# A change to a kernel

A Trainium2 kernel in raw Bass. Each change is traced through the code before it is run; then its result is given, and at the end why.

## The kernel

This version passes the check below. Parts that the changes do not touch are left out, as marked.

~~~python
from contextlib import ExitStack
import concourse.bass as bass
import numpy as np
from concourse import mybir
ALU = mybir.AluOpType
ACT = mybir.ActivationFunctionType
AX = mybir.AxisListType
F32 = mybir.dt.float32
F32R = mybir.dt.float32r
F16 = mybir.dt.float16
I16 = mybir.dt.int16
U16 = mybir.dt.uint16
RMAX = bass.bass_isa.ReduceOp.max
B, T, H, NH, HD, I = 4, 1024, 512, 16, 32, 1536
N = B * T
NT = N // 128
OT = I // 128
CC = H // 128
NCH = N // 512
MAGIC = 12582912.0
QMAX = 32767.0
SCALE = float(np.float32(1.0) / np.sqrt(np.float32(HD)))
NU = B * NH // 2
NPAIR = NU // 2
LEAD = 4
class Program:
    def __init__(self, nc, ctx):
        self.nc, self.ctx = nc, ctx
        self.q = {e: [] for e in ("pe", "act", "dve", "pool", "sp")}
        self.sems, self.count = {}, {}
        self.seen = {e: {} for e in self.q}
    def sem(self, name):
        if name not in self.sems:
            self.sems[name] = self.ctx.enter_context(self.nc.semaphore(name))
            self.count[name] = 0
        return self.sems[name]
    def wait(self, eng, waits):
        for t in waits:
            if t is None:
                continue
            name, value = t
            if self.seen[eng].get(name, 0) >= value:
                continue
            self.seen[eng][name] = value
            s = self.sems[name]
            self.q[eng].append(lambda e, s=s, value=value: e.wait_ge(s, value))
    def op(self, eng, fn, waits, sig=True):
        self.wait(eng, waits)
        if not sig:
            self.q[eng].append(fn)
            return None
        name = "s_" + eng
        s = self.sem(name)
        self.count[name] += 1
        self.q[eng].append(lambda e: fn(e).then_inc(s, 1))
        return (name, self.count[name])
    def dma(self, key, out, in_, *waits, eng="sp"):
        self.wait(eng, waits)
        s = self.sem("d_" + key)
        self.count["d_" + key] += 16
        self.q[eng].append(lambda e: e.dma_start(out, in_).then_inc(s, 16))
        return ("d_" + key, self.count["d_" + key])
    def barrier(self):
        now = [(n, v) for n, v in self.count.items()]
        for e in self.q:
            self.wait(e, now)
    def mm(self, o, l, r, start, stop, *w, sig=False, skip=False):
        return self.op("pe", lambda e: e.matmul(o, l, r, start=start, stop=stop, skip_group_check=skip), w, sig)
    def tr(self, o, i, ident, *w, sig=False):
        return self.op("pe", lambda e: e.transpose(o, i, ident), w, sig)
    def act(self, o, i, f, *w, scale=1.0, bias=0.0):
        return self.op("act", lambda e: e.activation(o, i, f, bias=bias, scale=scale), w)
    def tt(self, eng, o, a, b, op, *w, sig=True):
        return self.op(eng, lambda e: e.tensor_tensor(o, a, b, op), w, sig)
    def ts(self, eng, o, a, s1, s2, op0, op1, *w, sig=True):
        if op1 is None:
            return self.op(eng, lambda e: e.tensor_scalar(o, a, s1, None, op0), w, sig)
        return self.op(eng, lambda e: e.tensor_scalar(o, a, s1, s2, op0, op1), w, sig)
    def stt(self, o, a, s, b, op0, op1, *w):
        return self.op("dve", lambda e: e.scalar_tensor_tensor(o, a, s, b, op0, op1), w)
    def maxabs(self, o, i, *w):
        return self.op("dve", lambda e: e.tensor_reduce(o, i, AX.X, ALU.max, apply_absolute_value=True), w)
    def rowmax(self, o, i, *w):
        return self.op("dve", lambda e: e.tensor_reduce(o, i, AX.X, ALU.max), w)
    def rowmin(self, o, i, *w):
        return self.op("dve", lambda e: e.tensor_reduce(o, i, AX.X, ALU.min), w)
    def product_max(self, o, a, b, acc, *w):
        return self.op("dve", lambda e: e.tensor_tensor_reduce(out=o, in0=a, in1=b, scale=1.0, scalar=0.0, op0=ALU.mult,
                                                               op1=ALU.max, accum_out=acc), w)
    def recip(self, o, i, *w):
        return self.op("dve", lambda e: e.reciprocal(o, i), w)
    def copy(self, eng, o, i, *w):
        return self.op(eng, lambda e: e.tensor_copy(o, i), w)
    def fill(self, eng, o, v, *w):
        return self.op(eng, lambda e: e.memset(o, v), w)
class Arena:
    def __init__(self, nc):
        self.nc, self.at, self.end = nc, (nc.sbuf_base + 63) // 64 * 64, nc.sbuf_usable_end // 64 * 64
    def __call__(self, name, shape, dt):
        size = int(np.prod(shape[1:])) * {F32: 4, F32R: 4, F16: 2, I16: 2, U16: 2}[dt]
        t = self.nc.alloc_sbuf_tensor_at(name, shape, dt, offset=self.at)
        self.at += (size + 63) // 64 * 64
        assert self.at <= self.end, (name, self.at, self.end)
        return t
def flamingo_block_kernel(nc, x, ctx_in, gx, gf, wg, wu, wd, cos_d, sin_d, id_d, bias_d, out):
    with ExitStack() as ctx:
        P = Program(nc, ctx)
        A = Arena(nc)
# ... lines 109 to 111 left out
        def _(e):
            for f in P.q["sp"]:
                f(e)
        @block.tensor
        def _(e):
            for f in P.q["pe"]:
                f(e)
        @block.vector
        def _(e):
            for f in P.q["dve"]:
                f(e)
        @block.scalar
        def _(e):
            for f in P.q["act"]:
                f(e)
        @block.gpsimd
        def _(e):
            for f in P.q["pool"]:
                f(e)
def build(nc, ctx, P, A, x, ctx_in, gx, gf, wg, wu, wd, cos_d, sin_d, id_d, bias_d, out):
    x2_d = nc.dram_tensor("x2_scratch", (N, H), F32).ap()
    gate_d = nc.dram_tensor("gate_scratch", (OT, 128, N), F32).ap()
    up_d = nc.dram_tensor("up_scratch", (OT, 128, N), F32).ap()
    wt_d = [[nc.dram_tensor(f"wt{m}{j}_scratch", (128, OT, H), F16).ap() for j in range(2)] for m in range(3)]
# ... lines 136 to 138 left out
    out_rows = out.rearrange("b t c -> (b t) c")
    x2r = x2_d.rearrange("(b i p) c -> b p i c", b=B, p=128)
    quad = [ctx.enter_context(nc.psum_tensor(f"quad{i}", [128, 1024], F32)) for i in range(4)]
    slotb = quad[0:2]
    score = [quad[2][:, 0:512], quad[2][:, 512:1024]]
    odb = [quad[3][:, 0:512], quad[3][:, 512:1024]]
    ident = A("ident", [128, 128], F32)
    gg = A("gg", [128, 2], F32)
    tg = A("tg", [128, 2], F32)
    half = A("half", [128, 8], F32)
    mv1 = A("mv1", [128, NT, 2], F32)
# ... lines 150 to 158 left out
    mxg = A("mxg", [128, 48], F32)
    start_of_phase = A.at
    t_id = P.dma("id", ident[:, :], id_d)
    P.dma("g", gg[:, 0:1], gx.rearrange("(a n) -> a n", a=1).to_broadcast([128, 1]))
    t_g = P.dma("g", gg[:, 1:2], gf.rearrange("(a n) -> a n", a=1).to_broadcast([128, 1]))
    t_tg = P.act(tg[:, :], gg[:, :], ACT.Tanh, t_g)
    t_half = P.fill("pool", half[:, :], -0.5)
    NXL, NWL, NWQ, NP = 4, 4, 3, 3
    cos = A("cos", [128, 8, HD], F32)
    sin = A("sin", [128, 8, HD], F32)
    biasf = A("biasf", [32, T], F32)
    biasr = A("biasr", [32, T], F32R)
    ones = A("ones", [128, HD], F32)
    xg = [A(f"xg{i}", [128, 8, 128], F32) for i in range(4)]
    cg = [A(f"cg{i}", [128, 8, 128], F32) for i in range(4)]
    xn = A("xn", [128, 8, 128], F32)
    t1 = [A(f"t1{i}", [128, 8, 128], F32) for i in range(2)]
    t2 = A("t2", [128, 8, 128], F32)
    hi = [A(f"hi{i}", [128, T], F32R) for i in range(2)]
    lo = [A(f"lo{i}", [128, T], F32R) for i in range(2)]
    QA = [A(f"QA{i}", [128, 2 * T], F32R) for i in range(4)]
    KA = [A(f"KA{i}", [128, 2 * T], F32R) for i in range(4)]
    Pb = [A(f"P{i}", [128, 2, 512], F32) for i in range(NP)]
    odT = [A(f"odT{i}", [128, T], F32) for i in range(2)]
    rdn = [A(f"rdn{i}", [128, 8, 2], F32) for i in range(2)]
    x2s = [A(f"x2s{i}", [128, 8, 128], F32) for i in range(2)]
    cm = [A(f"cm{i}", [128, 16], F32) for i in range(2)]
    crow = [A(f"crow{i}", [16, 128], F32R) for i in range(2)]
    st1 = [A(f"st1{i}", [128, 6], F32) for i in range(2)]
    st2 = A("st2", [128, 8, 4, 6], F32)
    rmx = A("rmx", [128, 8, 4], F32)
    rmn = A("rmn", [128, 8, 4], F32)
    ya = [A(f"ya{i}", [128, 8], F32) for i in range(4)]
    xl = [A(f"xl{i}", [128, H], F32) for i in range(NXL)]
    wsc = A("wsc", [128, 12 * 16], F32)
    wrc = A("wrc", [128, 12 * 16], F32)
    wl = [A(f"wl{i}", [128, 512], F32) for i in range(NWL)]
    wq = [A(f"wq{i}", [128, 512], F32) for i in range(NWQ)]
    wh = [[A(f"wh{i}{j}", [128, 512], F16) for j in range(2)] for i in range(2)]
    end_of_attention = A.at
    P.dma("cs", cos[:, :, :], cos_d)
    t_cs = P.dma("cs", sin[:, :, :], sin_d)
    t_bf = P.dma("bias", biasf[:, :], bias_d)
    t_ones = P.fill("pool", ones[:, :], 1.0)
    slot_free = [None, None]
    slot_at = [0]
    def slot():
        k = slot_at[0] % 2
        slot_at[0] += 1
        return k, slotb[k]
# ... lines 209 to 212 left out
        t0 = P.tt("pool", nwt[1][:, :], nwt[0][:, :], half[:, :], ALU.pow, t, t_half)
# ... lines 214 to 219 left out
    xl_free = [None] * NXL
    st_free = [None, None]
    t_rs1 = [None] * B
    t_xl = {}
    def ln1_steps(first, last):
        a, z = 8 * first, 8 * last
        for n in range(a, z + 2):
            if n < z:
                k = n % NXL
                t_xl[n] = P.dma(f"xl{k}", xl[k][:, :], x_rows[128 * n:128 * n + 128, :], xl_free[k])
            if n >= a + 2:
                m = n - 2
                t = P.op("dve", lambda e, m=m: e.bn_stats(st1[m % 2][:, :], xl[m % NXL][:, :]), [t_xl[m], st_free[m % 2]])
                xl_free[m % NXL] = t
                st_free[m % 2] = P.op("dve", lambda e, m=m: e.bn_aggr(mv1[:, m, :], st1[m % 2][:, :]), [t])
                if m % 8 == 7:
                    t_rs1[m // 8] = rstd(mv1, rs1, m // 8, st_free[m % 2])
            yield
    wl_free = [None] * NWL
    wq_free = [None] * NWQ
    wh_free = [[None] * 2, [None] * 2]
    sc_free = [None]
    t_w = [[None] * 4 for _ in range(3)]
    n_w = [0]
    def w_tile(m, k):
        if m < 2:
            return (wg, wu)[m][128 * k:128 * k + 128, :]
        return wd[128 * (k // 3):128 * (k // 3) + 128, 512 * (k % 3):512 * (k % 3) + 512]
    def weight_steps(m):
        loaded, scaled = {}, {}
        def load(k):
            j = n_w[0] % NWL
            n_w[0] += 1
            loaded[k] = (j, P.dma(f"wl{j}", wl[j][:, :], w_tile(m, k), wl_free[j]))
# ... lines 254 to 262 left out
        t_rc = P.recip(wrc[:, :], wsc[:, :], t, sc_free[0])
# ... lines 264 to 269 left out
        yield
        t = P.ts("dve", wmx[:, 4 * m + 2:4 * m + 3], wmx[:, 4 * m + 1:4 * m + 2], 1.0 / 256.0, None, ALU.mult, None, t_mx)
        t = P.recip(wmx[:, 4 * m + 3:4 * m + 4], wmx[:, 4 * m + 2:4 * m + 3], t)
        t_sc = P.ts("dve", wsc[:, :], wsc[:, :], wmx[:, 4 * m + 3:4 * m + 4], None, ALU.mult, None, t)
        for k in range(14):
            if k + 2 < 12:
                load(k + 2)
            if k < 12:
                j, t = loaded[k]
                c = k % NWQ
                blk = wl[j][:, :].rearrange("p (b e) -> p b e", e=32)
                rb = wrc[:, 16 * k:16 * k + 16].unsqueeze(2).to_broadcast([128, 16, 32])
                sb = wsc[:, 16 * k:16 * k + 16].unsqueeze(2).to_broadcast([128, 16, 32])
                t = P.tt("dve", blk, blk, rb, ALU.mult, t, t_rc)
                t = P.ts("dve", wl[j][:, :], wl[j][:, :], MAGIC, MAGIC, ALU.add, ALU.subtract, t)
                t = P.tt("pool", wq[c][:, :].rearrange("p (b e) -> p b e", e=32), blk, sb, ALU.mult, t, t_sc, wq_free[c])
                wl_free[j] = t
                scaled[k] = t
                sc_free[0] = t
            if k >= 2:
                n = k - 2
                c, h = n % NWQ, n % 2
                s, ps = slot()
                for a in range(4):
                    tp = P.tr(ps[:, 128 * a:128 * a + 128], wq[c][:, 128 * a:128 * a + 128], ident[:, :],
                              scaled[n], slot_free[s], t_id, sig=a == 3)
                wq_free[c] = tp
# ... lines 297 to 299 left out
                for i, tw in ((0, th), (1, tl)):
                    if m < 2:
                        dst, src = wt_d[m][i][:, n, :], wh[h][i][:, :]
                    else:
                        ct, pc = n // 3, n % 3
                        dst = wt_d[m][i][:, 4 * pc:4 * pc + 4, 128 * ct:128 * ct + 128]
                        src = wh[h][i][:, :].rearrange("p (a n) -> p a n", a=4)
                    wh_free[h][i] = P.dma(f"wh{h}{i}", dst, src, tw)
                t_w[m] = wh_free[0] + wh_free[1]
            yield
    t_load = [None] * NPAIR
    xg_free = [None] * 4
    cg_free = [None] * 4
    t_rope = [[None, None] for _ in range(NPAIR)]
    xn_free = [None]
    t1_free = [None, None]
    t2_free = [None]
    hi_free = [None, None]
    def load_pair(p):
        b, g, k = p // 4, p % 4, p % 4
        c = slice(128 * g, 128 * g + 128)
        tb = P.dma(f"cg{k}", cg[k][:, :, :], cr[b, :, :, c], cg_free[k])
        ta = P.dma(f"xg{k}", xg[k][:, :, :], xr[b, :, :, c], xg_free[k])
        t_load[p] = (ta, tb)
    def normalize(p):
        b, k = p // 4, p % 4
        for i in range(8):
            n = 8 * b + i
            t = P.ts("dve", xn[:, i, :], xg[k][:, i, :], mv1[:, n, 0:1], rs1[:, n:n + 1], ALU.subtract, ALU.mult,
                     t_load[p][0], t_rs1[b], xn_free[0])
        return t
    def rope(p, w, ts_):
        src = cg[p % 4] if w else xn
        v = src[:, :, :].rearrange("p i (h d) -> p i h d", d=HD)
        o1 = t1[w][:, :, :].rearrange("p i (h d) -> p i h d", d=HD)
        o2 = t2[:, :, :].rearrange("p i (h d) -> p i h d", d=HD)
        cb = cos[:, :, :].unsqueeze(2).to_broadcast([128, 8, 4, HD])
        sb = sin[:, :, :].unsqueeze(2).to_broadcast([128, 8, 4, HD])
        ta = P.tt("pool", o1, v, cb, ALU.mult, ts_, t_cs, t1_free[w])
        P.tt("pool", o2[:, :, :, 0:16], v[:, :, :, 16:32], sb[:, :, :, 0:16], ALU.mult, t2_free[0])
        tb = P.tt("pool", o2[:, :, :, 16:32], v[:, :, :, 0:16], sb[:, :, :, 16:32], ALU.mult)
        t = P.tt("pool", t1[w][:, :, :], t1[w][:, :, :], t2[:, :, :], ALU.add, ta, tb)
        t2_free[0] = t
        if w == 0:
            xn_free[0] = tb
        t_rope[p][w] = t
    t_hl = [[None, None] for _ in range(NPAIR)]
    def transposed(p, w):
        s, ps = slot()
        for i in range(8):
            tp = P.tr(ps[:, 128 * i:128 * i + 128], t1[w][:, i, :], ident[:, :], t_rope[p][w], slot_free[s], t_id, sig=i == 7)
        t1_free[w] = tp
        th = P.act(hi[w][:, :], ps[:, :], ACT.Copy, tp, hi_free[w])
        tl = P.tt("dve", lo[w][:, :], ps[:, :], hi[w][:, :], ALU.subtract, th, hi_free[w])
        slot_free[s] = tl
        t_hl[p][w] = (th, tl)
    buf_free = [None] * 4
    t_stack = [None] * NU
    def stack(p):
        (qh, ql), (kh, kl) = t_hl[p]
        for j in range(2):
            u = 2 * p + j
            k = u % 4
            h0 = 2 * (u % 8)
            for a in range(2):
                r = slice(32 * (2 * j + a), 32 * (2 * j + a) + 32)
                c = slice(a * T, a * T + T)
                for w, dst, rows in ((0, QA[k], ((hi, qh), (hi, qh), (lo, ql))), (1, KA[k], ((hi, kh), (lo, kl), (hi, kh)))):
                    for n, (src, ts_) in enumerate(rows):
                        P.dma(f"st{k}", dst[32 * n:32 * n + 32, c].bitcast(F32), src[w][r, :].bitcast(F32), ts_, buf_free[k])
            for i in range(2):
                t = P.dma(f"st{k}", KA[k][96 + i:97 + i, :].bitcast(F32).rearrange("a (h t) -> a h t", h=2),
                          biasr[16 * i + h0:16 * i + h0 + 2, :].bitcast(F32), t_bias, *t_aux[k])
            t_stack[u] = t
        for w in range(2):
            hi_free[w] = t_stack[2 * p + 1]
    cm_free = [None, None]
    crow_free = [None, None]
    t_max = [None] * NU
    t_c = [None] * NU
    def max_step(u, s):
        qt, a = s // 2, s % 2
        k = u % 4
        sl, ps = slot()
        for c in range(2):
            tp = P.mm(ps[:, 512 * c:512 * c + 512], QA[k][0:98, a * T + 128 * qt:a * T + 128 * qt + 128],
                      KA[k][0:98, a * T + 512 * c:a * T + 512 * c + 512], True, True,
                      slot_free[sl], t_stack[u], *t_aux[k], sig=c == 1)
        t = P.rowmax(cm[u % 2][:, 8 * a + qt:8 * a + qt + 1], ps[:, :], tp, cm_free[u % 2])
        slot_free[sl] = t
        t_max[u] = t
    def row_of_maxima(u):
        k = u % 2
        sl, ps = slot()
        tp = P.mm(ps[0:16, 0:128], cm[k][:, :], ident[:, :], True, True, slot_free[sl], t_max[u], t_id, sig=True)
        cm_free[k] = tp
        t = P.act(crow[k][:, :], ps[0:16, 0:128], ACT.Copy, tp, crow_free[k], scale=-1.0)
        slot_free[sl] = t
        t_c[u] = P.dma(f"crow{k}", QA[u % 4][98:99, :].bitcast(F32).rearrange("a (n q) -> a n q", q=128),
                       crow[k][:, :].bitcast(F32), t, t_max[u])
        crow_free[k] = t_c[u]
    S_free = [None, None]
    P_free = [None] * NP
    OD_free = [None, None]
    od_out = [None, None]
    n_step = [0]
    t_od = {}
    def exp_step(u, s):
        qc, kt = s // 8, s % 8
        k = u % 4
        pb = n_step[0] % NP
        n_step[0] += 1
        te = []
        for a in range(2):
            tp = P.mm(score[a], KA[k][0:99, a * T + 128 * kt:a * T + 128 * kt + 128],
                      QA[k][0:99, a * T + 512 * qc:a * T + 512 * qc + 512], True, True,
                      S_free[a], t_c[u], sig=True)
            t = P.act(Pb[pb][:, a, :], score[a], ACT.Exp, tp, P_free[pb], scale=SCALE)
            S_free[a] = t
            te.append(t)
        if s == 15:
            buf_free[k] = tp
        return (u, qc, kt, pb, te)
    def pv_step(u, qc, kt, pb, te):
        p, j = u // 2, u % 2
        z = (2 * u + qc) % 2
        od = odb[z]
        for a in range(2):
            c = 32 * (2 * j + a)
            P.mm(od[32 * a:32 * a + 32, :], cg[p % 4][:, kt, c:c + 32], Pb[pb][:, a, :], kt == 0, kt == 7,
                 OD_free[z], *te, t_load[p][1], t_ones)
        for a in range(2):
            tp = P.mm(od[64 + 32 * a:96 + 32 * a, :], ones[:, :], Pb[pb][:, a, :], kt == 0, kt == 7, sig=a == 1)
        P_free[pb] = tp
        if kt == 7:
            if qc == 1 and j == 1:
                cg_free[p % 4] = tp
            t = P.act(odT[u % 2][:, 512 * qc:512 * qc + 512], od, ACT.Copy, tp, od_out[u % 2])
            OD_free[z] = t
            t_od[(u, qc)] = t
    x2s_free = [None, None]
    rdn_free = [None, None]
    t_x2 = {}
    t_store = [None] * NPAIR
    def post(u):
        p, j = u // 2, u % 2
        b, g, k = p // 4, p % 4, p % 4
        y = x2s[p % 2][:, :, 64 * j:64 * j + 64]
        sl, ps = slot()
        for i in range(8):
            tp = P.tr(ps[:, 128 * i:128 * i + 128], odT[u % 2][:, 128 * i:128 * i + 128], ident[:, :],
                      slot_free[sl], t_od[(u, 0)], t_od[(u, 1)], sig=i == 7)
        od_out[u % 2] = tp
        v = ps[:, :].rearrange("p (i c) -> p i c", c=128)
        t = P.recip(rdn[j][:, :, :], v[:, :, 64::32], tp, rdn_free[j])
        t = P.ts("dve", rdn[j][:, :, :], rdn[j][:, :, :], tg[:, 0:1], None, ALU.mult, None, t, t_tg)
        t = P.tt("dve", y.rearrange("p i (h d) -> p i h d", d=HD), v[:, :, 0:64].rearrange("p i (h d) -> p i h d", d=HD),
                 rdn[j][:, :, :].unsqueeze(3).to_broadcast([128, 8, 2, HD]), ALU.mult, t, x2s_free[p % 2])
        slot_free[sl] = t
        rdn_free[j] = t
        t_x2[u] = P.tt("pool", y, y, xg[k][:, :, 64 * j:64 * j + 64], ALU.add, t)
        if j == 1:
            xg_free[k] = t_x2[u]
            t_store[p] = P.dma(f"x2s{p % 2}", x2r[b, :, :, 128 * g:128 * g + 128], x2s[p % 2][:, :, :], t_x2[u - 1], t_x2[u])
    st2_free = [None]
    t_st2 = [None]
    def post_stats(p, part):
        g, y = p % 4, x2s[p % 2]
        if part < 2:
            for i in range(4 * part, 4 * part + 4):
                t = P.op("dve", lambda e, i=i: e.bn_stats(st2[:, i, g, :], y[:, i, :]), [t_x2[2 * p + 1], t_x2[2 * p], st2_free[0]])
        elif part == 2:
            t = P.rowmax(rmx[:, :, g], y[:, :, :], t_x2[2 * p + 1], st2_free[0])
        else:
            t = P.rowmin(rmn[:, :, g], y[:, :, :], t_x2[2 * p + 1], st2_free[0])
            x2s_free[p % 2] = t
        t_st2[0] = t
    t_ym = [None]
    ya_free = [None]
    def ln2(b):
        s = slice(8 * b, 8 * b + 8)
        for i in range(8):
            t = P.op("dve", lambda e, i=i: e.bn_aggr(mv2[:, 8 * b + i, :], st2[:, i, :, :].rearrange("p g s -> p (g s)")), [t_st2[0]])
        ta = P.rowmax(ya[0][:, :], rmx[:, :, :], t_st2[0], ya_free[0])
        tb = P.rowmin(ya[1][:, :], rmn[:, :, :], t_st2[0])
        st2_free[0] = tb
        tr = rstd(mv2, rs2, b, t)
        t = P.tt("dve", ya[2][:, :], ya[0][:, :], mv2[:, s, 0], ALU.subtract, ta, t)
        t = P.tt("dve", ya[3][:, :], mv2[:, s, 0], ya[1][:, :], ALU.subtract, tb)
        t = P.tt("dve", ya[0][:, :], ya[2][:, :], ya[3][:, :], ALU.max, t)
        t = P.tt("dve", ymax[:, s], ya[0][:, :], rs2[:, s], ALU.mult, t, tr)
        ya_free[0] = t
        t_ym[0] = t
    def side():
        for m in range(3):
            for _ in weight_steps(m):
                yield
                yield
    load_pair(0)
    rope(0, 1, t_load[0][1])
    for _ in ln1_steps(0, 1):
        pass
    rope(0, 0, normalize(0))
    transposed(0, 1)
    transposed(0, 0)
    t_bias = P.copy("dve", biasr[:, :], biasf[:, :], t_bf)
    t_aux = []
    for i in range(4):
        t_aux.append([P.fill("dve", QA[i][96:128, :].bitcast(F32), 1.0), P.fill("dve", KA[i][96:128, :].bitcast(F32), 1.0)])
    jobs = [ln1_steps(1, B), side()]
    def side_step():
        while jobs:
            try:
                next(jobs[0])
                return
            except StopIteration:
                jobs.pop(0)
    prev = None
    for U in range(-2, NU + 2):
        for s in range(16):
            m = U * 16 + s + 16 + LEAD
            if U % 2 == 0:
                p = (U + 4) // 2
                if p < NPAIR and s == 0:
                    load_pair(p)
                if p < NPAIR and s == 4:
                    while t_rs1[p // 4] is None:
                        side_step()
                    rope(p, 1, t_load[p][1])
                    rope(p, 0, normalize(p))
                if s == 1 and (U + 2) // 2 < NPAIR:
                    stack((U + 2) // 2)
            cur = exp_step(U, s) if 0 <= U < NU else None
            if U % 2 == 1 and s in (5, 10) and (U + 3) // 2 < NPAIR:
                transposed((U + 3) // 2, 1 if s == 5 else 0)
            if m % 16 == 1 and 0 < m // 16 <= NU:
                row_of_maxima(m // 16 - 1)
            if 0 <= m // 16 < NU:
                max_step(m // 16, m % 16)
            if prev is not None:
                pv_step(*prev)
            prev = cur
            if s == 3 and 1 <= U <= NU:
                post(U - 1)
            if U % 2 == 0 and 2 <= U <= NU:
                p = U // 2 - 1
                if s in (5, 6, 7, 8):
                    post_stats(p, s - 5)
                if s == 9 and p % 4 == 3:
                    ln2(p // 4)
            if U >= 0:
                side_step()
    while jobs:
        side_step()
    gq_at = A.end - 2 * OT * N
    gq = nc.alloc_sbuf_tensor_at("gq", [128, OT, N], I16, offset=gq_at)
    Wg = [nc.alloc_sbuf_tensor_at(f"Wg{i}", [128, OT, H], F16, offset=A.end - (2 - i) * 2 * OT * H) for i in range(2)]
    A.at = start_of_phase
    x_hi = A("x_hi", [128, CC, N], F16)
    x_lo = A("x_lo", [128, CC, N], F16)
    NEV, GW = 3, 1024
    ev = [A(f"ev{i}", [128, GW], F32) for i in range(NEV)]
    after_x = A.at
    NXF = 4
# ... lines 564 to 566 left out
    def scalar():
        k = n_qs[0]
        n_qs[0] += 1
        return qs[:, k:k + 1]
    def global_max(src, *w):
        a, b = red[2 * n_red[0]], red[2 * n_red[0] + 1]
        n_red[0] += 1
        t = P.rowmax(a[:, :], src, *w)
        t = P.op("pool", lambda e: e.partition_all_reduce(b[:, :], a[:, :], 128, RMAX), [t])
        return b, t
# ... lines 577 to 591 left out
    b0, t = global_max(ymax[:, :], t_ym[0])
# ... lines 593 to 602 left out
    def load_x(n):
        k = n % NXF
        t_xf[n] = P.dma(f"xf{k}", xf[k][:, :], x2_d[128 * n:128 * n + 128, :], xf_free[k], *end)
    def quant_x(n):
        k = n % NXF
        t = P.ts("dve", xf[k][:, :], xf[k][:, :], mv2[:, n, 0:1], rs2[:, n:n + 1], ALU.subtract, ALU.mult, t_xf[n])
        t_xt[n] = P.ts("dve", xf[k][:, :], xf[k][:, :], rx, MAGIC, ALU.mult, ALU.add, t, t_sx)
# ... lines 610 to 612 left out
        ps = quad[3][:, 512 * z:512 * z + 512]
# ... lines 614 to 616 left out
        src = ps.rearrange("p (a n) -> p a n", a=4)
# ... lines 618 to 663 left out
    A.at = after_x
    NGT, NSG = 3, 2
# ... lines 666 to 677 left out
    t_f2 = P.ts("dve", f2, sg, 1.0 / 65536.0, None, ALU.mult, None, t_sg)
    def view(n):
        return gq[:, n // 4, GW * (n % 4):GW * (n % 4) + GW]
    def load_gate(n):
        k = n % NGT
        t_gt[n] = P.dma(f"gt{k}", gt[k][:, :], gate_d[n // 4, :, GW * (n % 4):GW * (n % 4) + GW],
                        gt_free[k], t_gd[(n // 4, n % 4)], gate_done)
    def sigmoid(n, *w):
        k = n % NSG
        t = P.act(sgm[k][:, :], view(n), ACT.Sigmoid, t_gq[n], sgm_free[k], t_sg, scale=sg)
        t = P.ts("dve", sgq[k][:, :], sgm[k][:, :], 65536.0, 65535.0, ALU.mult, ALU.min, t, sgq_free[k])
        sgm_free[k] = t
        return t
# ... lines 691 to 701 left out
    def gate_b(n, r2, t_r2):
        k = n % NSG
        t = sigmoid(n)
        t = P.stt(view(n), sgq[k][:, :], r2, view(n), ALU.mult, ALU.mult, t, t_r2)
        sgq_free[k] = t
        t_gq[n] = t
    Wu_free = [gate_done, gate_done]
    t_wu = [None, None]
    def load_wu(ot):
        k = ot % 2
        for i in range(2):
            t_wu[k] = P.dma(f"Wu{k}", Wu[k][i][:, 0, :], wt_d[1][i][:, ot, :], Wu_free[k], xf_free[0], xf_free[1], xf_free[2], xf_free[3])
# ... lines 714 to 738 left out
    A.at = start_of_phase
    NUF, NUQ = 4, 2
# ... lines 741 to 748 left out
    NXR = 3
# ... lines 750 to 755 left out
    n_uf = [0]
    def load_up(key, ot, sl, w):
        k = n_uf[0] % NUF
        n_uf[0] += 1
        t_uf[key] = (k, P.dma(f"uf{k}", uf[k][:, 0:w], up_d[ot, :, sl], uf_free[k], *end))
    def load_product(n):
        load_up(n, n // 4, slice(GW * (n % 4), GW * (n % 4) + GW), GW)
# ... lines 763 to 781 left out
    def load_o(ch, ot):
        load_up((ch, ot), ot, slice(512 * ch, 512 * ch + 512), 512)
# ... lines 784 to 806 left out
    def load_xr(n):
        k = n % NXR
        t_xr[n] = P.dma(f"xr2{k}", xr2[k][:, :], x2_d[128 * n:128 * n + 128, :], xr_free[k], *end)
# ... lines 810 to 813 left out
        ps = quad[z // 2][:, 512 * (z % 2):512 * (z % 2) + 512]
        sl = slice(128 * i, 128 * i + 128)
# ... lines 816 to 838 left out
_INS = ['x', 'ctx_1024', 'g_xattn', 'g_ffn', 'L0_ffn_w_gate', 'L0_ffn_w_up', 'L0_ffn_w_down']
def constants():
    inv = (1.0 / np.float32(10000.0) ** (np.arange(0, HD, 2, dtype=np.float32) / np.float32(HD))).astype(np.float32)
    ang = np.outer(np.arange(T, dtype=np.float32), inv).astype(np.float32)
    ang = np.concatenate([ang, ang], axis=-1).astype(np.float64)
    cos, sin = np.cos(ang).astype(np.float32), np.sin(ang).astype(np.float32)
    sin[:, :HD // 2] *= -1
    tab = lambda a: np.ascontiguousarray(a.reshape(8, 128, HD).transpose(1, 0, 2))
    slope = 2.0 ** (-8.0 * np.arange(1, NH + 1) / NH)
    row = slope.astype(np.float32).astype(np.float64)[:, None] * (np.arange(T) - (T - 1))[None, :] / SCALE
    top = (row.astype(np.float32).view(np.uint32) & np.uint32(0xFFFFF000)).view(np.float32)
    rest = (row - top).astype(np.float32)
    return {"cos": tab(cos), "sin": tab(sin), "ident": np.eye(128, dtype=np.float32),
            "alibi": np.concatenate([top, rest], axis=0)}
def kernel(**inputs):
    import numpy as _np
    import concourse.bacc as _bacc
    from concourse import mybir as _mybir
    from concourse.bass_utils import run_bass_kernel_spmd as _run
    nc = _bacc.Bacc("TRN2", target_bir_lowering=False, num_devices=1)
    arrays, args = {}, []
    given = {n: _np.ascontiguousarray(inputs[n]) for n in _INS}
    for name, a in {**given, **constants()}.items():
        arrays[f"in_{name}_dram"] = a
        args.append(nc.dram_tensor(f"in_{name}_dram", a.shape, _mybir.dt.from_np(a.dtype), kind="ExternalInput").ap())
    args.append(nc.dram_tensor("out_0_dram", (B, T, H), _mybir.dt.float32, kind="ExternalOutput").ap())
    flamingo_block_kernel(nc, *args)
    r = _run(nc, [arrays], core_ids=[0])
    return r.results[0]["out_0_dram"]
~~~

## The check

Each version is built for the chip and then run in the instruction-level simulator with its race detector on. The run must end, and the outputs must be finite and agree with the reference within bounds. A version can fail by a data race, a semaphore race, a deadlock, NaN or inf, wrong values, a read of memory that it has not written, or a refusal by the build. The simulator fills memory that was never written with NaN and refuses most reads of bytes that still belong to an earlier tile. The race detector takes semaphore waits and drains, with what follows from them, as order. Queue order serves between TensorE's matmuls and transposes, except in the row-tile case below; on another engine it does not order a compute instruction's write after an earlier compute instruction's read, whatever the distance. It also counts as data races, when nothing orders them, two engines on one PSUM bank and 32-partition quadrant, reads included; two matmuls from different row tiles of one tiling mode into one bank and quadrant; and two Pool instructions in which different Q7 cores both read or both write the same 16 partitions, the cores being counted from each operand's start partition. A wait on an engine's compute instruction covers its earlier compute instructions. Most reads of SBUF or PSUM bytes last written under another tensor's name are refused, padding included.

## Change 1, to the kernel above

~~~diff
--- before.py
+++ after.py
@@ -20,9 +20,9 @@
 MAGIC = 12582912.0
 QMAX = 32767.0
 SCALE = float(np.float32(1.0) / np.sqrt(np.float32(HD)))
-NU = B * NH // 2
-NPAIR = NU // 2
-LEAD = 4
+NQ = B * NH // 4
+NHALF = 2 * NQ
+LEAD = 2
 class Program:
     def __init__(self, nc, ctx):
         self.nc, self.ctx = nc, ctx
@@ -141,7 +141,7 @@
     quad = [ctx.enter_context(nc.psum_tensor(f"quad{i}", [128, 1024], F32)) for i in range(4)]
     slotb = quad[0:2]
     score = [quad[2][:, 0:512], quad[2][:, 512:1024]]
-    odb = [quad[3][:, 0:512], quad[3][:, 512:1024]]
+    num, den = quad[3][:, 0:512], quad[3][:, 512:1024]
     ident = A("ident", [128, 128], F32)
     gg = A("gg", [128, 2], F32)
     tg = A("tg", [128, 2], F32)
@@ -163,14 +163,13 @@
     t_g = P.dma("g", gg[:, 1:2], gf.rearrange("(a n) -> a n", a=1).to_broadcast([128, 1]))
     t_tg = P.act(tg[:, :], gg[:, :], ACT.Tanh, t_g)
     t_half = P.fill("pool", half[:, :], -0.5)
-    NXL, NWL, NWQ, NP = 4, 4, 3, 3
+    NXL, NWL, NWQ, NP = 4, 3, 2, 4
     cos = A("cos", [128, 8, HD], F32)
     sin = A("sin", [128, 8, HD], F32)
-    biasf = A("biasf", [32, T], F32)
     biasr = A("biasr", [32, T], F32R)
     ones = A("ones", [128, HD], F32)
-    xg = [A(f"xg{i}", [128, 8, 128], F32) for i in range(4)]
-    cg = [A(f"cg{i}", [128, 8, 128], F32) for i in range(4)]
+    xg = [A(f"xg{i}", [128, 8, 128], F32) for i in range(3)]
+    cg = [A(f"cg{i}", [128, 8, 128], F32) for i in range(3)]
     xn = A("xn", [128, 8, 128], F32)
     t1 = [A(f"t1{i}", [128, 8, 128], F32) for i in range(2)]
     t2 = A("t2", [128, 8, 128], F32)
@@ -178,9 +177,11 @@
     lo = [A(f"lo{i}", [128, T], F32R) for i in range(2)]
     QA = [A(f"QA{i}", [128, 2 * T], F32R) for i in range(4)]
     KA = [A(f"KA{i}", [128, 2 * T], F32R) for i in range(4)]
-    Pb = [A(f"P{i}", [128, 2, 512], F32) for i in range(NP)]
-    odT = [A(f"odT{i}", [128, T], F32) for i in range(2)]
-    rdn = [A(f"rdn{i}", [128, 8, 2], F32) for i in range(2)]
+    Pb = [A(f"P{i}", [128, 4, 512], F32) for i in range(NP)]
+    Ps = [A(f"Ps{i}", [128, 4, 512], F32) for i in range(2)]
+    numT = A("numT", [128, 512], F32)
+    denT = A("denT", [128, 512], F32)
+    rdn = [A(f"rdn{i}", [128, 4, 4], F32) for i in range(2)]
     x2s = [A(f"x2s{i}", [128, 8, 128], F32) for i in range(2)]
     cm = [A(f"cm{i}", [128, 16], F32) for i in range(2)]
     crow = [A(f"crow{i}", [16, 128], F32R) for i in range(2)]
@@ -189,16 +190,17 @@
     rmx = A("rmx", [128, 8, 4], F32)
     rmn = A("rmn", [128, 8, 4], F32)
     ya = [A(f"ya{i}", [128, 8], F32) for i in range(4)]
-    xl = [A(f"xl{i}", [128, H], F32) for i in range(NXL)]
     wsc = A("wsc", [128, 12 * 16], F32)
     wrc = A("wrc", [128, 12 * 16], F32)
+    x_and_w = A.at
+    xl = [A(f"xl{i}", [128, H], F32) for i in range(NXL)]
+    A.at = x_and_w
     wl = [A(f"wl{i}", [128, 512], F32) for i in range(NWL)]
     wq = [A(f"wq{i}", [128, 512], F32) for i in range(NWQ)]
     wh = [[A(f"wh{i}{j}", [128, 512], F16) for j in range(2)] for i in range(2)]
     end_of_attention = A.at
     P.dma("cs", cos[:, :, :], cos_d)
     t_cs = P.dma("cs", sin[:, :, :], sin_d)
-    t_bf = P.dma("bias", biasf[:, :], bias_d)
     t_ones = P.fill("pool", ones[:, :], 1.0)
     slot_free = [None, None]
     slot_at = [0]
@@ -307,43 +309,46 @@
                     wh_free[h][i] = P.dma(f"wh{h}{i}", dst, src, tw)
                 t_w[m] = wh_free[0] + wh_free[1]
             yield
-    t_load = [None] * NPAIR
-    xg_free = [None] * 4
-    cg_free = [None] * 4
-    t_rope = [[None, None] for _ in range(NPAIR)]
+    t_load = [None] * NQ
+    xg_free = [None] * 3
+    cg_free = [None] * 3
+    t_rope = [[None, None] for _ in range(NQ)]
     xn_free = [None]
     t1_free = [None, None]
     t2_free = [None]
     hi_free = [None, None]
-    def load_pair(p):
-        b, g, k = p // 4, p % 4, p % 4
+    def load_quad(p):
+        b, g, k = p // 4, p % 4, p % 3
         c = slice(128 * g, 128 * g + 128)
         tb = P.dma(f"cg{k}", cg[k][:, :, :], cr[b, :, :, c], cg_free[k])
         ta = P.dma(f"xg{k}", xg[k][:, :, :], xr[b, :, :, c], xg_free[k])
         t_load[p] = (ta, tb)
     def normalize(p):
-        b, k = p // 4, p % 4
+        b, k = p // 4, p % 3
         for i in range(8):
             n = 8 * b + i
             t = P.ts("dve", xn[:, i, :], xg[k][:, i, :], mv1[:, n, 0:1], rs1[:, n:n + 1], ALU.subtract, ALU.mult,
                      t_load[p][0], t_rs1[b], xn_free[0])
         return t
     def rope(p, w, ts_):
-        src = cg[p % 4] if w else xn
+        src = cg[p % 3] if w else xn
         v = src[:, :, :].rearrange("p i (h d) -> p i h d", d=HD)
         o1 = t1[w][:, :, :].rearrange("p i (h d) -> p i h d", d=HD)
         o2 = t2[:, :, :].rearrange("p i (h d) -> p i h d", d=HD)
         cb = cos[:, :, :].unsqueeze(2).to_broadcast([128, 8, 4, HD])
         sb = sin[:, :, :].unsqueeze(2).to_broadcast([128, 8, 4, HD])
         ta = P.tt("pool", o1, v, cb, ALU.mult, ts_, t_cs, t1_free[w])
+        yield
         P.tt("pool", o2[:, :, :, 0:16], v[:, :, :, 16:32], sb[:, :, :, 0:16], ALU.mult, t2_free[0])
         tb = P.tt("pool", o2[:, :, :, 16:32], v[:, :, :, 0:16], sb[:, :, :, 16:32], ALU.mult)
+        yield
         t = P.tt("pool", t1[w][:, :, :], t1[w][:, :, :], t2[:, :, :], ALU.add, ta, tb)
         t2_free[0] = t
         if w == 0:
             xn_free[0] = tb
         t_rope[p][w] = t
-    t_hl = [[None, None] for _ in range(NPAIR)]
+        yield
+    t_hl = [[None, None] for _ in range(NQ)]
     def transposed(p, w):
         s, ps = slot()
         for i in range(8):
@@ -354,13 +359,12 @@
         slot_free[s] = tl
         t_hl[p][w] = (th, tl)
     buf_free = [None] * 4
-    t_stack = [None] * NU
+    t_stack = [[None, None] for _ in range(NQ)]
     def stack(p):
         (qh, ql), (kh, kl) = t_hl[p]
         for j in range(2):
-            u = 2 * p + j
-            k = u % 4
-            h0 = 2 * (u % 8)
+            k = 2 * (p % 2) + j
+            h0 = 4 * (p % 4) + 2 * j
             for a in range(2):
                 r = slice(32 * (2 * j + a), 32 * (2 * j + a) + 32)
                 c = slice(a * T, a * T + T)
@@ -370,104 +374,115 @@
             for i in range(2):
                 t = P.dma(f"st{k}", KA[k][96 + i:97 + i, :].bitcast(F32).rearrange("a (h t) -> a h t", h=2),
                           biasr[16 * i + h0:16 * i + h0 + 2, :].bitcast(F32), t_bias, *t_aux[k])
-            t_stack[u] = t
+            t_stack[p][j] = t
         for w in range(2):
-            hi_free[w] = t_stack[2 * p + 1]
+            hi_free[w] = t_stack[p][1]
     cm_free = [None, None]
     crow_free = [None, None]
-    t_max = [None] * NU
-    t_c = [None] * NU
-    def max_step(u, s):
-        qt, a = s // 2, s % 2
-        k = u % 4
+    t_max = [None] * NHALF
+    t_c = [None] * NHALF
+    def max_step(H, n):
+        p, qc, h, qt = H // 2, H % 2, n % 4, n // 4
+        j, a = h // 2, h % 2
+        k = 2 * (p % 2) + j
+        q0 = a * T + 512 * qc + 128 * qt
         sl, ps = slot()
         for c in range(2):
-            tp = P.mm(ps[:, 512 * c:512 * c + 512], QA[k][0:98, a * T + 128 * qt:a * T + 128 * qt + 128],
+            tp = P.mm(ps[:, 512 * c:512 * c + 512], QA[k][0:98, q0:q0 + 128],
                       KA[k][0:98, a * T + 512 * c:a * T + 512 * c + 512], True, True,
-                      slot_free[sl], t_stack[u], *t_aux[k], sig=c == 1)
-        t = P.rowmax(cm[u % 2][:, 8 * a + qt:8 * a + qt + 1], ps[:, :], tp, cm_free[u % 2])
+                      slot_free[sl], t_stack[p][j], *t_aux[k], sig=c == 1)
+        t = P.rowmax(cm[H % 2][:, 4 * h + qt:4 * h + qt + 1], ps[:, :], tp, cm_free[H % 2])
         slot_free[sl] = t
-        t_max[u] = t
-    def row_of_maxima(u):
-        k = u % 2
+        t_max[H] = t
+    def row_of_maxima(H):
+        p, qc, k = H // 2, H % 2, H % 2
         sl, ps = slot()
-        tp = P.mm(ps[0:16, 0:128], cm[k][:, :], ident[:, :], True, True, slot_free[sl], t_max[u], t_id, sig=True)
+        tp = P.mm(ps[0:16, 0:128], cm[k][:, :], ident[:, :], True, True, slot_free[sl], t_max[H], t_id, sig=True)
         cm_free[k] = tp
         t = P.act(crow[k][:, :], ps[0:16, 0:128], ACT.Copy, tp, crow_free[k], scale=-1.0)
         slot_free[sl] = t
-        t_c[u] = P.dma(f"crow{k}", QA[u % 4][98:99, :].bitcast(F32).rearrange("a (n q) -> a n q", q=128),
-                       crow[k][:, :].bitcast(F32), t, t_max[u])
-        crow_free[k] = t_c[u]
+        for j in range(2):
+            u = 2 * (p % 2) + j
+            for a in range(2):
+                q0 = a * T + 512 * qc
+                t_c[H] = P.dma(f"crow{k}", QA[u][98:99, q0:q0 + 512].bitcast(F32).rearrange("a (n q) -> a n q", q=128),
+                               crow[k][8 * j + 4 * a:8 * j + 4 * a + 4, :].bitcast(F32), t, t_max[H])
+        crow_free[k] = t_c[H]
     S_free = [None, None]
-    P_free = [None] * NP
-    OD_free = [None, None]
-    od_out = [None, None]
+    P_free = [()] * NP
     n_step = [0]
-    t_od = {}
-    def exp_step(u, s):
-        qc, kt = s // 8, s % 8
-        k = u % 4
-        pb = n_step[0] % NP
-        n_step[0] += 1
-        te = []
-        for a in range(2):
-            tp = P.mm(score[a], KA[k][0:99, a * T + 128 * kt:a * T + 128 * kt + 128],
-                      QA[k][0:99, a * T + 512 * qc:a * T + 512 * qc + 512], True, True,
-                      S_free[a], t_c[u], sig=True)
-            t = P.act(Pb[pb][:, a, :], score[a], ACT.Exp, tp, P_free[pb], scale=SCALE)
-            S_free[a] = t
-            te.append(t)
-        if s == 15:
+    t_sum = {}
+    Ps_free = [None, None]
+    def scores(H, kt, h, pb):
+        p, qc, j, a = H // 2, H % 2, h // 2, h % 2
+        k = 2 * (p % 2) + j
+        tp = P.mm(score[a], KA[k][0:99, a * T + 128 * kt:a * T + 128 * kt + 128],
+                  QA[k][0:99, a * T + 512 * qc:a * T + 512 * qc + 512], True, True, S_free[a], t_c[H], sig=True)
+        t = P.act(Pb[pb][:, h, :], score[a], ACT.Exp, tp, *P_free[pb], scale=SCALE)
+        S_free[a] = t
+        if qc == 1 and kt == 7:
             buf_free[k] = tp
-        return (u, qc, kt, pb, te)
-    def pv_step(u, qc, kt, pb, te):
-        p, j = u // 2, u % 2
-        z = (2 * u + qc) % 2
-        od = odb[z]
-        for a in range(2):
-            c = 32 * (2 * j + a)
-            P.mm(od[32 * a:32 * a + 32, :], cg[p % 4][:, kt, c:c + 32], Pb[pb][:, a, :], kt == 0, kt == 7,
-                 OD_free[z], *te, t_load[p][1], t_ones)
-        for a in range(2):
-            tp = P.mm(od[64 + 32 * a:96 + 32 * a, :], ones[:, :], Pb[pb][:, a, :], kt == 0, kt == 7, sig=a == 1)
-        P_free[pb] = tp
+        return t
+    def pair_sum(H, n, b0, b1, t0, t1_):
+        t_sum[(H, n)] = P.tt("pool", Ps[n % 2][:, :, :], Pb[b0][:, :, :], Pb[b1][:, :, :], ALU.add, t0, t1_, Ps_free[n % 2])
+        for k in (b0, b1):
+            P_free[k] = P_free[k] + (t_sum[(H, n)],)
+    num_free, den_free = [None], [None]
+    numT_free, denT_free = [None], [None]
+    t_numT, t_denT = {}, {}
+    def pv_step(H, kt, pb, te):
+        p, qc = H // 2, H % 2
+        for h in range(4):
+            tp = P.mm(num[32 * h:32 * h + 32, :], cg[p % 3][:, kt, 32 * h:32 * h + 32], Pb[pb][:, h, :], kt == 0, kt == 7,
+                      num_free[0], te, t_load[p][1], sig=h == 3)
+        P_free[pb] = P_free[pb] + (tp,)
+        if kt % 2 == 1 and kt > 1:
+            n = (kt - 3) // 2
+            for h in range(4):
+                td = P.mm(den[32 * h:32 * h + 32, :], ones[:, :], Ps[n % 2][:, h, :], n == 0, False,
+                          den_free[0], t_sum[(H, n)], t_ones, sig=h == 3)
+            Ps_free[n % 2] = td
+        if kt >= 6:
+            for h in range(4):
+                tp = P.mm(den[32 * h:32 * h + 32, :], ones[:, :], Pb[pb][:, h, :], False, kt == 7, sig=h == 3)
+            P_free[pb] = (tp,)
         if kt == 7:
-            if qc == 1 and j == 1:
-                cg_free[p % 4] = tp
-            t = P.act(odT[u % 2][:, 512 * qc:512 * qc + 512], od, ACT.Copy, tp, od_out[u % 2])
-            OD_free[z] = t
-            t_od[(u, qc)] = t
+            if qc == 1:
+                cg_free[p % 3] = tp
+            num_free[0] = t_numT[H] = P.act(numT[:, :], num, ACT.Copy, tp, numT_free[0])
+            den_free[0] = t_denT[H] = P.act(denT[:, :], den, ACT.Copy, tp, denT_free[0])
     x2s_free = [None, None]
     rdn_free = [None, None]
     t_x2 = {}
-    t_store = [None] * NPAIR
-    def post(u):
-        p, j = u // 2, u % 2
-        b, g, k = p // 4, p % 4, p % 4
-        y = x2s[p % 2][:, :, 64 * j:64 * j + 64]
+    t_store = [None] * NQ
+    def post(H):
+        p, qc = H // 2, H % 2
+        b, g, k = p // 4, p % 4, p % 3
+        y = x2s[p % 2][:, 4 * qc:4 * qc + 4, :]
         sl, ps = slot()
         for i in range(8):
-            tp = P.tr(ps[:, 128 * i:128 * i + 128], odT[u % 2][:, 128 * i:128 * i + 128], ident[:, :],
-                      slot_free[sl], t_od[(u, 0)], t_od[(u, 1)], sig=i == 7)
-        od_out[u % 2] = tp
-        v = ps[:, :].rearrange("p (i c) -> p i c", c=128)
-        t = P.recip(rdn[j][:, :, :], v[:, :, 64::32], tp, rdn_free[j])
-        t = P.ts("dve", rdn[j][:, :, :], rdn[j][:, :, :], tg[:, 0:1], None, ALU.mult, None, t, t_tg)
-        t = P.tt("dve", y.rearrange("p i (h d) -> p i h d", d=HD), v[:, :, 0:64].rearrange("p i (h d) -> p i h d", d=HD),
-                 rdn[j][:, :, :].unsqueeze(3).to_broadcast([128, 8, 2, HD]), ALU.mult, t, x2s_free[p % 2])
+            src = (numT if i < 4 else denT)[:, 128 * (i % 4):128 * (i % 4) + 128]
+            tp = P.tr(ps[:, 128 * i:128 * i + 128], src, ident[:, :], slot_free[sl], t_numT[H], t_denT[H], sig=i == 7)
+        numT_free[0] = denT_free[0] = tp
+        v = ps[:, 0:512].rearrange("p (i h d) -> p i h d", i=4, d=HD)
+        d = ps[:, 512:1024].rearrange("p (i c) -> p i c", c=128)
+        t = P.recip(rdn[qc][:, :, :], d[:, :, 0::32], tp, rdn_free[qc])
+        t = P.ts("dve", rdn[qc][:, :, :], rdn[qc][:, :, :], tg[:, 0:1], None, ALU.mult, None, t, t_tg)
+        t = P.tt("dve", y.rearrange("p i (h d) -> p i h d", d=HD), v,
+                 rdn[qc][:, :, :].unsqueeze(3).to_broadcast([128, 4, 4, HD]), ALU.mult, t, x2s_free[p % 2])
         slot_free[sl] = t
-        rdn_free[j] = t
-        t_x2[u] = P.tt("pool", y, y, xg[k][:, :, 64 * j:64 * j + 64], ALU.add, t)
-        if j == 1:
-            xg_free[k] = t_x2[u]
-            t_store[p] = P.dma(f"x2s{p % 2}", x2r[b, :, :, 128 * g:128 * g + 128], x2s[p % 2][:, :, :], t_x2[u - 1], t_x2[u])
+        rdn_free[qc] = t
+        t_x2[H] = P.tt("pool", y, y, xg[k][:, 4 * qc:4 * qc + 4, :], ALU.add, t)
+        if qc == 1:
+            xg_free[k] = t_x2[H]
+            t_store[p] = P.dma(f"x2s{p % 2}", x2r[b, :, :, 128 * g:128 * g + 128], x2s[p % 2][:, :, :], t_x2[H - 1], t_x2[H])
     st2_free = [None]
     t_st2 = [None]
     def post_stats(p, part):
         g, y = p % 4, x2s[p % 2]
         if part < 2:
             for i in range(4 * part, 4 * part + 4):
-                t = P.op("dve", lambda e, i=i: e.bn_stats(st2[:, i, g, :], y[:, i, :]), [t_x2[2 * p + 1], t_x2[2 * p], st2_free[0]])
+                t = P.op("dve", lambda e, i=i: e.bn_stats(st2[:, i, g, :], y[:, i, :]), [t_x2[2 * p], t_x2[2 * p + 1], st2_free[0]])
         elif part == 2:
             t = P.rowmax(rmx[:, :, g], y[:, :, :], t_x2[2 * p + 1], st2_free[0])
         else:
@@ -491,21 +506,36 @@
         ya_free[0] = t
         t_ym[0] = t
     def side():
+        for i in range(NWL):
+            wl_free[i] = xl_free[i]
+        wq_free[0] = xl_free[NWL]
         for m in range(3):
             for _ in weight_steps(m):
                 yield
                 yield
-    load_pair(0)
-    rope(0, 1, t_load[0][1])
+    def prepare(p):
+        yield from rope(p, 1, t_load[p][1])
+        yield from rope(p, 0, normalize(p))
+    load_quad(0)
+    for _ in rope(0, 1, t_load[0][1]):
+        pass
     for _ in ln1_steps(0, 1):
         pass
-    rope(0, 0, normalize(0))
-    transposed(0, 1)
-    transposed(0, 0)
-    t_bias = P.copy("dve", biasr[:, :], biasf[:, :], t_bf)
+    for _ in rope(0, 0, normalize(0)):
+        pass
+    load_quad(1)
+    load_quad(2)
+    t = P.dma("bias", Pb[NP - 1][0:32, 0:2, :].rearrange("p a n -> p (a n)"), bias_d)
+    t_bias = P.copy("dve", biasr[:, :], Pb[NP - 1][0:32, 0:2, :].rearrange("p a n -> p (a n)"), t)
+    P_free[NP - 1] = (t_bias,)
     t_aux = []
     for i in range(4):
         t_aux.append([P.fill("dve", QA[i][96:128, :].bitcast(F32), 1.0), P.fill("dve", KA[i][96:128, :].bitcast(F32), 1.0)])
+    transposed(0, 1)
+    transposed(0, 0)
+    stack(0)
+    for _ in prepare(1):
+        pass
     jobs = [ln1_steps(1, B), side()]
     def side_step():
         while jobs:
@@ -515,40 +545,60 @@
             except StopIteration:
                 jobs.pop(0)
     prev = None
-    for U in range(-2, NU + 2):
-        for s in range(16):
-            m = U * 16 + s + 16 + LEAD
-            if U % 2 == 0:
-                p = (U + 4) // 2
-                if p < NPAIR and s == 0:
-                    load_pair(p)
-                if p < NPAIR and s == 4:
-                    while t_rs1[p // 4] is None:
-                        side_step()
-                    rope(p, 1, t_load[p][1])
-                    rope(p, 0, normalize(p))
-                if s == 1 and (U + 2) // 2 < NPAIR:
-                    stack((U + 2) // 2)
-            cur = exp_step(U, s) if 0 <= U < NU else None
-            if U % 2 == 1 and s in (5, 10) and (U + 3) // 2 < NPAIR:
-                transposed((U + 3) // 2, 1 if s == 5 else 0)
-            if m % 16 == 1 and 0 < m // 16 <= NU:
-                row_of_maxima(m // 16 - 1)
-            if 0 <= m // 16 < NU:
-                max_step(m // 16, m % 16)
-            if prev is not None:
-                pv_step(*prev)
-            prev = cur
-            if s == 3 and 1 <= U <= NU:
-                post(U - 1)
-            if U % 2 == 0 and 2 <= U <= NU:
-                p = U // 2 - 1
-                if s in (5, 6, 7, 8):
-                    post_stats(p, s - 5)
-                if s == 9 and p % 4 == 3:
-                    ln2(p // 4)
-            if U >= 0:
+    pending = []
+    for g in range(-8 - LEAD, 8 * NHALF + 10):
+        hf, s = g // 8, g % 8
+        m = g + 8 + LEAD
+        p, qc = hf // 2, hf % 2
+        inside = 0 <= hf < NHALF
+        if hf >= 0 and qc == 0 and s == 4 and 3 <= p + 2 < NQ:
+            load_quad(p + 2)
+        if hf >= 0 and qc == 0 and s == 6 and p + 2 < NQ:
+            while t_rs1[(p + 2) // 4] is None:
                 side_step()
+            pending.append(prepare(p + 2))
+        if pending and next(pending[0], True):
+            pending.pop(0)
+        if (g == -4 or (hf >= 0 and qc == 0 and s == 1 and p > 0)) and max(p, 0) + 1 < NQ:
+            if g == -4:
+                transposed(1, 1)
+                transposed(1, 0)
+            stack(max(p, 0) + 1)
+        if hf >= 0 and qc == 1 and s in (5, 7) and p + 2 < NQ:
+            transposed(p + 2, 1 if s == 5 else 0)
+        if inside:
+            pb = n_step[0] % NP
+            n_step[0] += 1
+            te = [scores(hf, s, 0, pb), scores(hf, s, 1, pb)]
+        hm, im = m // 8, m % 8
+        if 0 <= hm < NHALF:
+            max_step(hm, 2 * im)
+        if inside:
+            te.append(scores(hf, s, 2, pb))
+        if im == 0 and 1 <= hm <= NHALF:
+            row_of_maxima(hm - 1)
+        if 0 <= hm < NHALF:
+            max_step(hm, 2 * im + 1)
+        if inside:
+            te.append(scores(hf, s, 3, pb))
+        if prev is not None:
+            pv_step(*prev)
+        if inside:
+            P_free[pb] = ()
+            if s in (1, 3, 5):
+                pair_sum(hf, s // 2, prev[2], pb, prev[3], te[3])
+            prev = (hf, s, pb, te[3])
+        else:
+            prev = None
+        if s == 2 and 1 <= hf <= NHALF:
+            post(hf - 1)
+        if qc == 0 and 1 <= p <= NQ:
+            if s in (4, 5, 6, 7):
+                post_stats(p - 1, s - 4)
+        if qc == 1 and s == 0 and 1 <= p <= NQ and p % 4 == 0:
+            ln2(p // 4 - 1)
+        if hf >= 0:
+            side_step()
     while jobs:
         side_step()
     gq_at = A.end - 2 * OT * N
@@ -846,8 +896,9 @@
     tab = lambda a: np.ascontiguousarray(a.reshape(8, 128, HD).transpose(1, 0, 2))
     slope = 2.0 ** (-8.0 * np.arange(1, NH + 1) / NH)
     row = slope.astype(np.float32).astype(np.float64)[:, None] * (np.arange(T) - (T - 1))[None, :] / SCALE
-    top = (row.astype(np.float32).view(np.uint32) & np.uint32(0xFFFFF000)).view(np.float32)
-    rest = (row - top).astype(np.float32)
+    part = lambda a: (a.astype(np.float32).view(np.uint32) & np.uint32(0xFFFFF000)).view(np.float32)
+    top = part(row)
+    rest = part(row - top)
     return {"cos": tab(cos), "sin": tab(sin), "ident": np.eye(128, dtype=np.float32),
             "alibi": np.concatenate([top, rest], axis=0)}
 def kernel(**inputs):
~~~

### Trace

1. The hunks, in order.
- Constants: `NU`, `NPAIR` become `NQ = 16`, `NHALF = 32`; `LEAD = 2`.
- PSUM: `odb` becomes `num` and `den`, one bank each of `quad[3]`.
- Pools: `NWL` 4→3, `NWQ` 3→2, `NP` 3→4; `biasf` dropped; `xg`, `cg` three deep; `Pb` widened to four heads; `Ps`, `numT`, `denT` added; `rdn` reshaped.
- `xl` overlays `wl`/`wq` through `A.at = x_and_w`.
- `load_quad`, `normalize` use `p % 3`; `rope` becomes a generator.
- `stack`, `max_step`, `row_of_maxima` use halves of a quad.
- `scores`, `pair_sum`, `pv_step`, `post` are rewritten.
- `side` passes `xl_free` to `wl_free` and `wq_free[0]`; the bias is staged in `Pb[3]`.
- New main loop over `g`; `rest` truncated too.

2. Space. Removed bytes per partition: `biasf` 4096, `xg`/`cg` 8192, `odT` 8192, `xl` overlay 8192, `wl` 2048, `wq` 2048. Added: `Pb` 32768−12288 = 20480, `Ps` 16384, `numT`+`denT` 4096. The net is +8192. The attention list from `cos` to `wh` adds to 209152 bytes. The printed tiles before it are 1152 (`ident` 512, three 64s, `mv1` 256, `mxg` 192), giving 210304 of about 212992. Lines 150 to 158 and the base must fit in the remaining 2688. Members of that group such as `rs1`, `mv2`, `rs2` and `ymax` are 128 or 256 bytes each, so no overflow is shown, although the exact total cannot be formed.

3. Overlay `xl`/`wl`/`wq`. `xl[0..2]` are `wl[0..2]`, `xl[3]` is `wq[0]`. Can a weight load land while LN statistics still read? `jobs` runs `ln1_steps(1, B)` to the end before the body of `side()` starts, and the body copies `xl_free[0..2]` into `wl_free` and `xl_free[3]` into `wq_free[0]`. `load` waits `wl_free[j]`, and the Pool write waits `wq_free[c]`. Each is written under its new name before its printed read. The handover is ordered.

4. `wq` with two buffers. The consumer trails by two: `for k in range(14)`, and `n = k - 2`. The writer uses `c = k % NWQ`, the reader `c, h = n % NWQ, n % 2`. With `NWQ = 3` at k = 2 the writer takes slot 2 and the reader slot 0. With `NWQ = 2` both take slot 0. What happens at each trip?
- k = 0: Pool writes tile 0 to `wq[0]`, waiting `wq_free[0]` (the old `xl_free[3]`).
- k = 1: Pool writes tile 1 to `wq[1]`.
- k = 2: the `P.tt("pool", wq[c]...)` line comes first and writes tile 2 to `wq[0]`, still with that old `wq_free[0]`. Only afterwards does `P.tr(ps[...], wq[c]...)` for n = 0 read `wq[0]`, waiting `scaled[0]`.
- k = 3: the same on `wq[1]`, with `wq_free[1]` still `None`.
- k = 4: Pool writes tile 4 to `wq[0]` after n = 0's transposes, but before n = 2's are issued; those wait only `scaled[2]`.
- k = 11 writes slot 1 before n = 9 reads slot 1. Trips 12 and 13 have no write.

5. Does another wait order the pair at k = 2? The transposes wait `scaled[0]`, `slot_free[s]` and `t_id`. `slot_free[s]` is a DVE or ACT instruction issued before this iteration's Pool write, so it cannot imply `scaled[2]`. No PE wait added earlier can name that new Pool count. In the other direction, Pool's wait on tile 2 is its DVE quantisation result, `t_sc`, and the stale `wq_free[0]`; none comes from the n = 0 transposes, which are later in the stream. The left-out lines of `weight_steps` lie before the writer or after `wq_free[c] = tp`, and cannot put a wait between these printed lines. Thus a Pool write and a TensorE read of `wq[0]` are unordered. The Trainium skill's architecture page states that engines run in parallel and synchronise only through semaphores. If tile 2's write lands first, tile 2 is also transposed in tile 0's place.

6. `wl` with three buffers in the printed pass: `load(k + 2)` at k takes the slot of k − 1, whose `wl_free` was set by that trip's Pool read. The first pass over the weights is left out. No fault is shown here.

7. `Pb`/`Ps`. Half 0: pair sums at s = 1, 3, 5 make n = 0, 1, 2, and `pv_step` consumes them at kt = 3, 5, 7, which adds exps 0 to 5; kt = 6 and 7 add directly. All eight are counted once. `pair_sum` n = 2 waits `Ps_free[0]`, set by kt = 3 during s = 4. The next half's n = 0 at s = 1 waits the `td` of kt = 7 issued at s = 0. `P_free[pb] = ()` comes after the four exps have waited, and the Pool and PE readers are then appended. `Pb[3]` carries `t_bias` into its first exp. These close.

8. PSUM. `num` and `den` are separate banks; `start` for `den` is `n == 0` once per quadrant, and different heads use different quadrants. ACT reads both after the final `tp`, and the next half waits `num_free[0]` and `den_free[0]`. `post` waits `t_numT[H]`, `t_denT[H]`, and the next copies wait its `tp`. No bank conflict is seen.

9. Three deep `cg`/`xg`: `load_quad(p + 2)` at s = 4 reuses quad p − 1; `cg_free` was set at s = 0 and `xg_free` by `post(2p - 1)` at s = 2. `stack(p + 1)` at s = 1 waits `buf_free` from the last scores of p − 1. Half 2p + 2 first uses it in `max_step` at s = 6 of hf = 2p. The four crow DMAs share a count, but readers wait the full final value. These are ordered.

10. Weighing: steps 2 and 6 leave only unseen sizes and lines. The collision of steps 4 and 5 is present on every schedule, from the first weight matrix, because the reuse distance is two while the writer precedes the reader in the trip. The forecast is a data race on `wq[0]` between Pool's write of tile 2 and TensorE's transposes of tile 0; wrong weight values would be its later symptom.

Verdict before the run: it fails with a data race (chance of passing: 3 in 100).

### Result

The version failed with a data race.

~~~text
RaceCondition: Single-core race (core 0)
WRITE(wq0_138) without proper synchronization with prior op READ(wq0_138) which is PE instruction #1138, but this WRITE is only synchronized with PE instructions through #1124.
Prior Instruction I-3764 :  PE Matmult wait:S[s_dve]>=375 out=[dt.float32@quad0_set:[[1024, 128], [1, 128]]] in=[dt.float32@ident_49_set:[[128, 128], [1, 128]], dt.float32@wq0_138_set:[[512, 128], [1, 128]]] start_tensor_calc=True stop_tensor_calc=True is_transpose=True tile_size=(128, 128) tile_position=(0, 0) 
Current Instruction I-20248 :  PL TensorTensor wait:S[s_dve]>=378 out=[dt.float32@wq0_138_set:[[512, 128], [1, 512]]] in=[dt.float32@wl2_137_set:[[512, 128], [1, 512]], dt.float32@wsc_129_set+32:[[192, 128], [1, 16], [0, 32]]] op=AluOpType.mult  update:S[s_pool]++1
~~~

## Trying a fix

Steps 4 and 5 found this fault: the Pool write with `wsc_129_set+32` and `s_dve` 378 is tile 2 into `wq0_138`; PE #1138 transposes tile 0, while Pool has synchronised only through #1124. A lag of one trip keeps two buffers and makes `wq_free[c]` name that read.

~~~diff
--- before.py
+++ after.py
@@ -274,5 +274,5 @@
         t = P.recip(wmx[:, 4 * m + 3:4 * m + 4], wmx[:, 4 * m + 2:4 * m + 3], t)
         t_sc = P.ts("dve", wsc[:, :], wsc[:, :], wmx[:, 4 * m + 3:4 * m + 4], None, ALU.mult, None, t)
-        for k in range(14):
+        for k in range(13):
             if k + 2 < 12:
                 load(k + 2)
@@ -289,6 +289,6 @@
                 scaled[k] = t
                 sc_free[0] = t
-            if k >= 2:
-                n = k - 2
+            if k >= 1:
+                n = k - 1
                 c, h = n % NWQ, n % 2
                 s, ps = slot()
~~~

Trip k now writes slot k % 2 and transposes tile k - 1 from the other slot; trip k + 1 waits for that transpose before rewriting it. Thirteen trips still cover tiles 0 to 11, and every wait names earlier work, so no deadlock appears. Space is unchanged. The main risk is a second fault hidden behind the race, in the attention halves or in left-out later lines; the printed handovers traced so far close. Chance of passing: 82 in 100.

The patched version failed with a data race.

~~~text
RaceCondition: Single-core race (core 0)
WRITE(x2s1_115) without proper synchronization with prior op READ(x2s1_115) that updates d_x2s1 to 112, but this WRITE only waited on d_x2s1 >= 96. The prior op is SDMA packets on HWDGE queue of SP (qSPDynamicHW) engines 0,1,2,3,4,5,6,7,8,9,10,11,12,13,14,15 (#791 on engine 0).
Prior Instruction I-1268 :  SP DMACopy wait:S[s_pool]>=289 out=[dt.float32@x2_scratch_set+1572992:[[512, 128], [65536, 8], [1, 128]]] in=[dt.float32@x2s1_115_set:[[1024, 128], [128, 8], [1, 128]]] queue=qSPDynamicHW mode=Copy oob_is_err=True cce_op=AluOpType.bypass single_packet=False ant_dge_precooked=True  update:S[d_x2s1]+=16
[cut]
~~~

### A second try, on top of the first

The first try's cause held: the `wq0_138` race is gone, and one it hid now shows. Stores of odd quads add 16 to `d_x2s1`, so 112 is the seventh, quad 13; offset 1572992 = 3·1024·512 + 128 agrees. The next writer of `x2s1_115` is quad 15, in `post`; the message's line for that write is cut. Its wait, `x2s_free[p % 2]`, names only the DVE minimum in `post_stats`, never `t_store`. Later awaited SP DMAs could cover that read only on the rings they share. `stack(15)` is issued at s = 1, before store 13 at s = 2; later row copies are split from [16, 128] to four of [4, 128], likely on fewer engines. That row-copy hunk set it off. Here the write itself should wait for its slot's previous store; no other awaited DMA guarantees that for quad 15.

~~~diff
--- before.py
+++ after.py
@@ -470,5 +470,5 @@
         t = P.ts("dve", rdn[qc][:, :, :], rdn[qc][:, :, :], tg[:, 0:1], None, ALU.mult, None, t, t_tg)
         t = P.tt("dve", y.rearrange("p i (h d) -> p i h d", d=HD), v,
-                 rdn[qc][:, :, :].unsqueeze(3).to_broadcast([128, 4, 4, HD]), ALU.mult, t, x2s_free[p % 2])
+                 rdn[qc][:, :, :].unsqueeze(3).to_broadcast([128, 4, 4, HD]), ALU.mult, t, x2s_free[p % 2], t_store[p - 2])
         slot_free[sl] = t
         rdn_free[qc] = t
~~~

Quad p's write now waits for the full count of store p - 2, the last DMA reader of that buffer. For p = 0 and 1 the negative index meets an entry still `None`, which `wait` skips. The store was issued two quads earlier and needs only earlier Pool results, so no deadlock follows. Pool's addition follows the DVE write. Space is unchanged. The remaining risk is a later overlay or handover in left-out lines that relied on the same incidental cover. Chance of passing: 80 in 100.

The patched version passed the check.

The pass confirms both added orders together; the patched version was not run on a chip. Making `post` wait for `t_store[p - 2]` cures the second fault, since the store reads the buffer that the write replaces. The first patch gives up one trip of lag. No run tested the row-copy hunk alone, so its blame is unproven. "issued two quads earlier" is false: three halves.

## Why change 1 failed

The deciding rule, that engines are ordered only by semaphores, is from the Trainium skill's architecture page. In the first kernel the same order in the trip was safe. With three slots, k = 3 is the next write of slot 0, and by then k = 2 had stored tile 0's `tp`. A chip could therefore transpose tile 2 in place of tile 0, which is a real harm (not run).

The second fault rests on another rule. Within one ring a later packet's write comes after an earlier packet's read, but nothing is ordered across engines. Where nothing that SP had waited for shows the store done, a wait on a later SP DMA therefore covers the store's read only on the rings that both use. The first kernel's `post` also named no store, so it must have passed on such incidental cover (inferred).

The trace in hindsight. Step 4 decided the first race, by running k = 2 with two slots: "`wq_free[0]` (the old `xl_free[3]`)" is what orders the write against earlier readers of the slot. Step 5 tested the remaining waits and found none between the pair. Step 2 left its space total open and sized `rs1`, `mv2`, `rs2` and `ymax` from left-out lines. The result settles that doubt, since the program was built and ran. Step 6 left the first weight pass unseen. Step 9 checked the reuse of `cg`, `xg` and the stacked buffers, but no step asked what holds back the reuse of `x2s` while its store reads it. The second race was there. The patched version passed.

To carry over. When a change shortens a buffer ring, compare the new depth with the consumer's lag and with whether the trip writes before it reads. With no other wait or drain that orders the pair, a depth equal to the lag is safe only if the reader's token is stored before the writer takes it. Count a DMA out of a buffer as a reader too: after a DMA that SP issued, as all are here, the next write by a compute instruction needs a wait from which it follows that all of that DMA's reads are done, and the DMA's own full count is the plainest one.
